# A change to a kernel

A Trainium2 kernel in Tile for eight cores. Each change is traced through the code before it is run; then its result is given, and at the end why.

## The inputs

From the reference program:

~~~python
kernel_name = 'mk_metaformer_d1_conv_nhwc384_1a5eb8'
_drawn_inputs = setup_float32
def setup_float32(seed: int = 0):
    np.random.seed(seed)
    _w = jnp.asarray
    def _rec_inputs():
        import jax
        import jax.numpy as jnp
        _gk = jax.random.key(0)
        x = -0.0005963 + 1.001 * jax.random.normal(jax.random.fold_in(_gk, 1), (8, 32, 32, 384), jnp.float32)
        return x
    x = _rec_inputs()
    def _L0_conv_setup():
        import jax, jax.numpy as jnp
        import numpy as np
        B, H, W, DIM = (8, 32, 32, 384)
        HEAD_DIM = 32
        NUM_HEADS = DIM // HEAD_DIM
        ATTN_DIM = NUM_HEADS * HEAD_DIM
        GP_NUM = 20
        key = jax.random.key(0)
        k1, k2, k3, k4 = jax.random.split(key, 4)
        x = jax.random.normal(k1, (B, H, W, DIM), dtype=jnp.float32)
        W_qkv = jax.random.normal(k2, (DIM, 3 * ATTN_DIM), dtype=jnp.float32) * DIM ** (-0.5)
        gp_w = jax.random.normal(k3, (GP_NUM, DIM), dtype=jnp.float32) * DIM ** (-0.5)
        t_param = jnp.ones((1,), dtype=jnp.float32)
        W_proj = jax.random.normal(k4, (ATTN_DIM, DIM), dtype=jnp.float32) * ATTN_DIM ** (-0.5)
        return {'x': x, 'W_qkv': W_qkv, 'gp_w': gp_w, 't_param': t_param, 'W_proj': W_proj}
    _L0_conv_all = _L0_conv_setup()
    _L0_conv_in = {k: v for k, v in _L0_conv_all.items() if k in ('W_qkv', 'gp_w', 't_param', 'W_proj', )}
    del _L0_conv_all
    def _L0_ffn_setup():
        import jax, jax.numpy as jnp
        import numpy as np
        D_MODEL = 384
        D_FF = 1536
        key = jax.random.key(0)
        k_x, k1, k2, k3, k4 = jax.random.split(key, 5)
        std = 0.02
        return {'x': jax.random.normal(k_x, (16, 2048, D_MODEL), dtype=jnp.float32), 'c_fc_1': std * jax.random.normal(k1, (1536, 32), dtype=jnp.float32), 'c_fc_2': std * jax.random.normal(k2, (1, 12), dtype=jnp.float32), 'c_proj_1': std * jax.random.normal(k3, (32, 1536), dtype=jnp.float32), 'c_proj_2': std * jax.random.normal(k4, (12, 1), dtype=jnp.float32)}
    _L0_ffn_all = _L0_ffn_setup()
    _L0_ffn_in = {k: v for k, v in _L0_ffn_all.items() if k in ('c_fc_1', 'c_fc_2', 'c_proj_1', 'c_proj_2', )}
    del _L0_ffn_all
    return {
        "x": x,
        "L0_conv_W_qkv": _L0_conv_in["W_qkv"],
        "L0_conv_gp_w": _L0_conv_in["gp_w"],
        "L0_conv_t_param": _L0_conv_in["t_param"],
        "L0_conv_W_proj": _L0_conv_in["W_proj"],
        "L0_ffn_c_fc_1": _L0_ffn_in["c_fc_1"],
        "L0_ffn_c_fc_2": _L0_ffn_in["c_fc_2"],
        "L0_ffn_c_proj_1": _L0_ffn_in["c_proj_1"],
        "L0_ffn_c_proj_2": _L0_ffn_in["c_proj_2"],
    }
def setup_float32(seed=0):
    import zlib
    import numpy as np
    out = dict(_drawn_inputs(seed))
    spreads = {}
    factors = {'L0_conv_gp_w': 8.0,
     'L0_ffn_c_fc_1': 8.0,
     'L0_ffn_c_fc_2': 8.0,
     'L0_ffn_c_proj_1': 8.0,
     'L0_ffn_c_proj_2': 8.0}
    for name, (base, spread) in spreads.items():
        noise = np.random.default_rng([zlib.crc32(name.encode()), seed]).standard_normal(out[name].shape)
        drawn = base * np.exp(spread * noise) if base else spread * noise
        out[name] = jnp.asarray(drawn.astype(out[name].dtype))
    for name, factor in factors.items():
        out[name] = (out[name] * factor).astype(out[name].dtype)
    return out
def setup_inputs():
    return {k: jnp.asarray(v).astype(jnp.bfloat16) for k, v in setup_float32(0).items()}
~~~

## The kernel

This version passes the check below.

~~~python
from concourse import bass, mybir
from concourse.masks import make_identity
from concourse.replica_groups import get_cc_xor_peer_info
BF = mybir.dt.bfloat16
F32 = mybir.dt.float32
AF = mybir.ActivationFunctionType
ALU = mybir.AluOpType
AX = mybir.AxisListType
NH = 12
NT = 8
GP = 20
SCALE = 32.0 ** -0.5
LEAD0 = 12
LEAD = 16
RAMP = (1, 9, 17, 25)
EARLY = 8
SEQ = [0, 2, 1, 3, 4, 6, 5, 7, 8, 10, 9, 11]
NDUP = 5
NWARM = 20
NKEEP = 128
PERM = [0, 2, 4, 6, 1, 3, 5, 7]
CHUNKS = [[0], [1], [2, 3], [4, 5], [6, 7]]
def input_shard_spec():
    return {"x": (("core_a", "core_b", "hbm"), None, None, None)}
def kernel(tc, ins, outs):
    nc = tc.nc
    x = ins["x"]
    out = outs[0]
    with tc.sbuf_pool(name="sb", bufs=1) as sb, tc.psum_pool(name="ps", bufs=2) as ps, \
            tc.sbuf_pool(name="wk", bufs=2) as wk:
        epool_cm = tc.sbuf_pool(name="ep", bufs=1)
        ep = epool_cm.__enter__()
        def pst(tag, dt=F32):
            n = 1024 if tag == "g" else 512
            return ps.tile([128, n if dt == F32 else 2 * n], dt, name="ps_" + tag, tag=tag,
                           bufs={"s": 3, "g": 2, "z": 1}[tag])
        xsb = sb.tile([128, NT, 416], BF, name="xsb")
        xv = x[0].rearrange("h w c -> (h w) c").rearrange("(t p) c -> p t c", p=128)
        tp = sb.tile([128, 1], BF, name="tp")
        wx = sb.tile([128, 3, 1184], BF, name="wx")
        gpin = sb.tile([GP, NH, 32], BF, name="gpin")
        wpx = sb.tile([128, 4, 416], BF, name="wpx")
        wpn = sb.tile([128, 3, 416], BF, name="wpn")
        f1 = sb.tile([128, 12, 32], BF, name="f1")
        p1 = sb.tile([32, 1536], BF, name="p1")
        c2 = sb.tile([32, 12], BF, name="c2")
        c2p = sb.tile([128, 12], BF, name="c2p")
        ms = tc.manual_schedule()
        ms.__enter__()
        nc.sync.dma_start(out=xsb[:, 0:2, 0:384], in_=xv[:, 0:2, :])
        nc.scalar.dma_start(out=xsb[:, 2:4, 0:384], in_=xv[:, 2:4, :])
        nc.sync.dma_start(out=xsb[:, 4:6, 0:384], in_=xv[:, 4:6, :])
        nc.scalar.dma_start(out=xsb[:, 6:8, 0:384], in_=xv[:, 6:8, :])
        nc.gpsimd.dma_start(out=tp[:], in_=ins["L0_conv_t_param"][:].unsqueeze(0).broadcast_to([128, 1]))
        nc.scalar.dma_start(out=gpin[:], in_=ins["L0_conv_gp_w"][:, :].flatten().rearrange("(h g d) -> g h d", h=NH, g=GP))
        nc.scalar.dma_start(out=c2[:], in_=ins["L0_ffn_c_fc_2"][:, :].broadcast_to([32, 12]))
        nc.sync.dma_start(out=wx[:, :, 0:1152], in_=ins["L0_conv_W_qkv"].rearrange("(k p) c -> p k c", p=128))
        nc.sync.dma_start(out=c2p[:], in_=ins["L0_ffn_c_proj_2"].rearrange("e o -> o e").broadcast_to([128, 12]))
        nc.sync.dma_start(out=wpn[:, :, 0:384], in_=ins["L0_conv_W_proj"].rearrange("(k p) c -> p k c", p=128))
        def late_loads():
            for q in range(4):
                nc.sync.dma_start(out=wpx[32 * q:32 * q + 32, :, 0:384],
                                  in_=ins["L0_conv_W_proj"][256:384, :].rearrange("(h d) c -> d h c", d=32))
            nc.sync.dma_start(out=f1[:], in_=ins["L0_ffn_c_fc_1"].rearrange("(i p) j -> p i j", p=128))
            nc.sync.dma_start(out=p1[:], in_=ins["L0_ffn_c_proj_1"][:, :])
        ident = sb.tile([128, 128], BF, name="ident")
        make_identity(nc, ident[:])
        mhalf = sb.tile([128, 4], F32, name="mhalf")
        nc.gpsimd.memset(mhalf[:], -0.5)
        mone = sb.tile([128, 4], F32, name="mone")
        nc.gpsimd.memset(mone[:], -1.0)
        ones = sb.tile([128, 32], BF, name="ones")
        nc.vector.memset(ones[:], 1.0)
        bd = sb.tile([128, 3, 4, GP], BF, name="bd")
        nc.vector.memset(bd[:], 0.0)
        gwt = sb.tile([128, NT, NH, 32], BF, name="gwt")
        nc.gpsimd.memset(gwt[:, :, :, GP:32], 0.0)
        gwzt = ep.tile([128, 2, 2, NT, 64], BF, name="gwzt")
        nc.vector.memset(gwzt[:], 0.0)
        epst = sb.tile([128, 1], F32, name="epst")
        nc.vector.memset(epst[:], 1e-6)
        tf = sb.tile([128, 4], F32, name="tf")
        rt = sb.tile([128, 1], F32, name="rt")
        dummy = sb.tile([128, 1], F32, name="dummy")
        nc.scalar.activation(tf[:, 0:1], tp[:], AF.Abs)
        nc.scalar.activation(tf[:, 1:2], tf[:, 0:1], AF.Exp, scale=-1.0)
        nc.scalar.activation(tf[:, 1:2], tf[:, 1:2], AF.Ln, bias=1.0)
        nc.scalar.activation(tf[:, 2:3], tp[:], AF.Relu)
        wz = ep.tile([128, 512], BF, name="wz")
        nc.vector.memset(wz[:], 0.0)
        pw = pst("g")
        def warm(n):
            for i in range(n):
                nc.tensor.matmul(pw[:, 0:512], lhsT=wz[:, 0:128], rhs=wz[:], start=True, stop=True)
        warm(NWARM)
        def warm_z(n):
            p = pst("z")
            for i in range(n):
                nc.tensor.matmul(p[:], lhsT=wz[:, 0:128], rhs=wz[:], start=True, stop=True)
        K1 = sb.tile([32, 32, 12], BF, name="K1")
        K2 = sb.tile([128, 32, 12], BF, name="K2")
        cs = sb.tile([32, 1], F32, name="cs")
        BDP = {}
        def make_bd(part):
            if part == 0:
                pg = BDP["p"] = pst("z", BF)
                for Q in range(3):
                    nc.tensor.transpose(pg[:, Q * 32:Q * 32 + GP],
                                        gpin[:, 4 * Q:4 * Q + 4, :].rearrange("g h d -> g (h d)"), ident[0:GP, 0:GP])
                return
            pg = BDP["p"]
            for j in range(4):
                r = slice(32 * j, 32 * j + 32)
                nc.vector.tensor_copy(bd[r, :, j, :], pg[r, 0:96].rearrange("p (q g) -> p q g", q=3)[:, :, 0:GP])
        def make_k():
            nc.vector.reduce_sum(cs[:], c2[:], axis=AX.X)
            nc.vector.tensor_scalar(cs[:], cs[:], 1.0 / 384.0, None, ALU.mult)
            nc.vector.tensor_scalar(K1[:], K1[:], cs[:], None, ALU.subtract)
        def make_m():
            pm = pst("z", BF)
            for kc in range(3):
                nc.tensor.transpose(pm[:, kc * 32:kc * 32 + 32],
                                    K1[:].rearrange("p j e -> p (j e)")[:, kc * 128:kc * 128 + 128], ident[0:32, 0:32])
            nc.vector.tensor_copy(wx[:, :, 1152:1184], pm[:, 0:96].rearrange("p (k j) -> p k j", k=3))
        mv = sb.tile([128, NT, 2], F32, name="mv")
        rstd = sb.tile([128, NT], F32, name="rstd")
        std = sb.tile([128, NT], F32, name="std")
        xh = sb.tile([128, NT, 384], BF, name="xh")
        xT = sb.tile([128, 3, 1024], BF, name="xT")
        pT = [pst("s", BF) for _ in range(3)]
        def l_stats(t):
            st = wk.tile([128, 6], F32, name="st", bufs=8)
            nc.vector.bn_stats(st[:], xsb[:, t, 0:384])
            return st
        def l_norm(t):
            nc.vector.tensor_scalar(xh[:, t, :], xsb[:, t, 0:384], mv[:, t, 0:1], rstd[:, t:t + 1], ALU.subtract, ALU.mult)
            for kc in range(3):
                nc.tensor.transpose(pT[kc][:, t * 128:(t + 1) * 128], xh[:, t, kc * 128:(kc + 1) * 128], ident[:])
        def l_rstd(a):
            nc.gpsimd.tensor_scalar(rstd[:, a], mv[:, a, 1], 1e-6, None, ALU.add)
            nc.gpsimd.tensor_tensor(rstd[:, a], rstd[:, a], mhalf[:, 0:4], ALU.pow)
        make_bd(0)
        sts = [l_stats(t) for t in range(4)]
        for t in range(4):
            nc.vector.bn_aggr(mv[:, t, :], sts[t][:])
        l_rstd(slice(0, 4))
        sts = [l_stats(t) for t in range(4, 8)]
        for t in range(4):
            nc.vector.bn_aggr(mv[:, 4 + t, :], sts[t][:])
        l_rstd(slice(4, 8))
        nc.gpsimd.affine_select(out=K1[:], in_=c2[:].unsqueeze(1).to_broadcast([32, 32, 12]), pattern=[[-1, 32], [0, 12]],
                                compare_op=ALU.is_equal, fill=0.0, base=0, channel_multiplier=1)
        for t in range(4):
            l_norm(t)
        make_bd(1)
        for t in range(4, 8):
            l_norm(t)
        warm(5)
        nc.scalar.activation(dummy[:], tf[:, 2:3], AF.Exp, scale=-1.0)
        nc.vector.tensor_copy(xT[:, 0, :], pT[0][:])
        nc.scalar.copy(xT[:, 1, :], pT[1][:])
        nc.vector.tensor_copy(xT[:, 2, :], pT[2][:])
        qkT = sb.tile([128, 3328], F32, name="qkT", tag="big", bufs=1)
        qkv_ = qkT[:].bitcast(BF)[:, 0:6144].rearrange("p (q w n) -> p q w n", q=3, w=2)
        qkR = ep.tile([128, 3, 2, 1024], BF, name="qkR")
        def rot_qk(Q):
            for a, b in ((0, 64), (64, 0)):
                nc.sync.dma_start(out=qkR[a:a + 64, Q, :, :], in_=qkv_[b:b + 64, Q, :, :])
        def qk_half(Q, w, half, tag, eng, p=None, po=0):
            if p is None:
                p = pst(tag)
            for kc in range(3):
                nc.tensor.matmul(p[:, po:po + 512], lhsT=wx[:, kc, w * 384 + Q * 128:w * 384 + Q * 128 + 128],
                                 rhs=xT[:, kc, half * 512:half * 512 + 512], start=(kc == 0), stop=(kc == 2))
            d = qkv_[:, Q, w, half * 512:half * 512 + 512]
            if eng == "a":
                nc.scalar.copy(d, p[:, po:po + 512])
            elif eng == "v":
                nc.vector.tensor_copy(d, p[:, po:po + 512])
        def qk_chunk(Q, w, c8):
            p = pst("s")
            for kc in range(3):
                nc.tensor.matmul(p[:, 0:128], lhsT=wx[:, kc, w * 384 + Q * 128:w * 384 + Q * 128 + 128],
                                 rhs=xT[:, kc, c8 * 128:c8 * 128 + 128], start=(kc == 0), stop=(kc == 2))
            nc.scalar.copy(qkv_[:, Q, w, c8 * 128:c8 * 128 + 128], p[:, 0:128])
        E = {}
        Z = {}
        GT = {}
        GZ = {}
        D = {}
        PVP = {}
        VV = {}
        nrm = sb.tile([128, 2, NH * NT], F32, name="nrm")
        rz = nrm[:, 0, :].rearrange("p (h t) -> p h t", h=NH)
        gwT = sb.tile([128, 3, 1024], BF, name="gwT")
        gwR = ep.tile([128, 3, 1024], BF, name="gwR")
        vsb = sb.tile([128, NT, 384], BF, name="vsb")
        outT = sb.tile([128, NH, 256], BF, name="outT")
        def s_half(h, mt, half):
            Q, j = divmod(SEQ[h], 4)
            src = qkv_
            if half == 0:
                E[h, mt] = ep.tile([128, 1024], BF, name="E", tag="E", bufs=29)
            elif h > 0 or mt >= NDUP:
                j = (j + 2) % 4
                src = qkR
            r = slice(32 * j, 32 * j + 32)
            p = pst("s")
            nc.tensor.matmul(p[:], lhsT=src[r, Q, 1, mt * 128:mt * 128 + 128],
                             rhs=src[r, Q, 0, half * 512:half * 512 + 512], start=True, stop=True)
            nc.scalar.activation(E[h, mt][:, half * 512:half * 512 + 512], p[:], AF.Exp, scale=SCALE)
        ZP = {}
        def zp_bank(w):
            if w not in ZP:
                ZP[w] = pst("z")
            return ZP[w]
        FRESH = {}
        def fresh(w):
            f = FRESH.setdefault(w, True)
            FRESH[w] = False
            return f
        def keep_warm(w, n):
            st = FRESH.get(w, True)
            nc.tensor.matmul(zp_bank(w)[:, 0:n], lhsT=wz[:, 0:128], rhs=wz[:, 0:n], start=st, stop=True,
                             skip_group_check=True)
        def z_part(h, mt):
            z = zp_bank(h - 2)
            st = fresh(h - 2)
            for nt in range(NT):
                nc.tensor.matmul(z[:, 256 + nt * 32:288 + nt * 32], lhsT=E[h, mt][:, nt * 128:nt * 128 + 128], rhs=ones[:],
                                 start=(st and nt == 0), stop=(mt == NT - 1), skip_group_check=True)
        def gz_buf(h):
            return gwzt[:, SEQ[h] % 2, (h // 4 * 2 + h % 2) % 2]
        def z_rec(h):
            nc.vector.reciprocal(rz[:, h, :], zp_bank(h - 2)[:, 256:512].rearrange("p (t c) -> p t c", c=32)[:, :, 0])
            o = 32 * (SEQ[h] % 2)
            nc.gpsimd.tensor_tensor(gz_buf(h)[:, :, o:o + GP], gwt[:, :, SEQ[h], 0:GP],
                                    rz[:, h, :].unsqueeze(2).to_broadcast([128, NT, GP]), ALU.mult)
        def z_tr(h, eng="a"):
            p = pst("s", BF)
            hi = SEQ[h] % 4 // 2
            for u in range(4):
                for half in range(2):
                    r = 64 * ((hi + half) % 2)
                    nc.tensor.transpose(p[r:r + 64, u * 128:u * 128 + 128], gz_buf(h)[:, 4 * half + u, :], ident[:],
                                        tile_position=(0, r))
            GT[h] = ep.tile([128, 512], BF, name="gzT", bufs=2)
            if eng == "a":
                nc.scalar.copy(GT[h][:], p[:, 0:512])
            else:
                nc.vector.tensor_copy(GT[h][:], p[:, 0:512])
        def g_half(h, mt, half):
            Q, j = divmod(SEQ[h], 4)
            src = gwT
            if half == 0:
                GZ[h, mt] = pst("g")
            else:
                j = (j + 2) % 4
                src = gwR
            r = slice(32 * j, 32 * j + 32)
            nc.tensor.matmul(GZ[h, mt][:, half * 512:half * 512 + 512], lhsT=src[r, Q, mt * 128:mt * 128 + 128],
                             rhs=GT[h][r, :], start=True, stop=True)
        def ttr(h, mt):
            if mt == 0:
                D[h] = wk.tile([128, NT], F32, name="D", bufs=3)
            e = E[h, mt]
            nc.vector.tensor_tensor_reduce(out=e[:], in0=GZ[h, mt][:], in1=e[:], scale=1.0, scalar=1e-8, op0=ALU.mult,
                                           op1=ALU.add, accum_out=D[h][:, mt:mt + 1])
        def vprep(h, a, b):
            rd = wk.tile([128, NT], F32, name="rd", bufs=3)
            n = b - a
            nc.gpsimd.tensor_tensor(rd[:, 0:n], D[h][:, a:b], mone[:, 0:n], ALU.pow)
            vv = wk.tile([128, 4, 32], BF, name="vv", bufs=3)
            nc.gpsimd.tensor_tensor(vv[:, 0:n, :], vsb[:, a:b, 32 * SEQ[h]:32 * SEQ[h] + 32],
                                    rd[:, 0:n].unsqueeze(2).to_broadcast([128, n, 32]), ALU.mult)
            for m in range(a, b):
                VV[h, m] = vv[:, m - a, :]
        def pv(h, mt):
            z = zp_bank(h)
            st = fresh(h)
            for q in range(4):
                nc.tensor.matmul(z[32 * q:32 * q + 32, 0:256], lhsT=VV[h, mt],
                                 rhs=E[h, mt][:, q * 256:q * 256 + 256], start=st, stop=(mt == NT - 1),
                                 tile_position=(0, 32 * q), skip_group_check=True)
        def pv_evac(h):
            nc.scalar.copy(outT[:, SEQ[h], :], zp_bank(h)[:, 0:256])
        LGE = {}
        def lg_part(Q, half, p=None, po=0, part=3):
            if p is None:
                p = pst("s")
            for u in range(4 if part & 1 else 0):
                t = 4 * half + u
                nc.tensor.matmul(p[:, po + u * 80:po + u * 80 + 80], lhsT=qkv_[:, Q, 0, t * 128:t * 128 + 128],
                                 rhs=bd[:, Q, :, :].rearrange("p j g -> p (j g)"), start=True, stop=True,
                                 skip_group_check=True)
            if not part & 2:
                return
            lg = wk.tile([128, 16, GP], BF, name="lge")
            nc.scalar.activation(lg[:].rearrange("p a g -> p (a g)"), p[:, po:po + 320], AF.Exp, scale=rt[:])
            LGE[Q, half] = lg
        gsum = nrm[:, 1, :].rearrange("p (q f a) -> p q f a", q=3, f=2)
        def lg_norm(Q, half):
            lg = LGE[Q, half]
            s = gsum[:, Q, half, :]
            nc.vector.reduce_sum(s, lg[:], axis=AX.X)
            nc.vector.reciprocal(s, s)
            nc.gpsimd.tensor_tensor(gwt[:, 4 * half:4 * half + 4, 4 * Q:4 * Q + 4, 0:GP],
                                    lg[:].rearrange("p (t j) g -> p t j g", t=4),
                                    s.rearrange("p (t j) -> p t j", t=4).unsqueeze(3).to_broadcast([128, 4, 4, GP]), ALU.mult)
        def lg_tr(Q, eng):
            p = pst("s", BF)
            for t in range(NT):
                nc.tensor.transpose(p[:, t * 128:t * 128 + 128],
                                    gwt[:, t, 4 * Q:4 * Q + 4, :].rearrange("p j g -> p (j g)"), ident[:])
            if eng == "a":
                nc.scalar.copy(gwT[:, Q, :], p[:])
            else:
                nc.vector.tensor_copy(gwT[:, Q, :], p[:])
            for a, b in ((0, 64), (64, 0)):
                nc.sync.dma_start(out=gwR[a:a + 64, Q, :], in_=gwT[b:b + 64, Q, :])
        nc.vector.tensor_tensor(tf[:, 1:2], tf[:, 1:2], tf[:, 2:3], ALU.add)
        nc.vector.reciprocal(rt[:], tf[:, 1:2])
        nc.vector.scalar_tensor_tensor(std[:], mv[:, :, 1], 1e-6, rstd[:], ALU.add, ALU.mult)
        make_k()
        pq = pst("g")
        pk = pst("g")
        qk_half(0, 0, 0, None, "a", pq, 0)
        qk_half(0, 1, 0, None, "v", pk, 0)
        qk_half(0, 0, 1, None, "a", pq, 512)
        qk_half(0, 1, 1, None, "v", pk, 512)
        rot_qk(0)
        late_loads()
        make_m()
        warm_z(3)
        FV = {}
        def f_v(t):
            u = t % 2
            if u == 0:
                FV["p"] = pst("g")
            p = FV["p"]
            for kc in range(3):
                nc.tensor.matmul(p[:, u * 512:u * 512 + 416], lhsT=xT[:, kc, t * 128:t * 128 + 128],
                                 rhs=wx[:, kc, 768:1184], start=(kc == 0), stop=(kc == 2))
            if u == 1:
                pv3 = p[:].rearrange("p (u c) -> p u c", u=2)
                nc.vector.tensor_copy(vsb[:, t - 1:t + 1, :], pv3[:, :, 0:384])
                for v in range(2):
                    nc.vector.tensor_scalar(xsb[:, t - 1 + v, 384:416], pv3[:, v, 384:416], std[:, t - 1 + v:t + v], None,
                                            ALU.mult)
        def f_lg():
            p = pst("g")
            for part in (1, 2):
                for half in range(2):
                    lg_part(0, half, p, 512 * half, part)
        def f_qk(Q, w, half):
            if half == 0:
                FV["qk"] = pst("g")
            p = FV["qk"]
            qk_half(Q, w, half, None, None, p, 512 * half)
            if half == 1:
                nc.vector.tensor_copy(qkv_[:, Q, w, :], p[:])
        fill = {0: [(f_v, 0)], 1: [(f_v, 1)], 2: [(f_lg,)], 3: [(f_v, 2), (lg_norm, 0, 0)], 4: [(f_v, 3), (lg_norm, 0, 1)],
                5: [(f_qk, 1, 0, 0)], 6: [(f_qk, 1, 0, 1), (lg_tr, 0, "v")], 7: [(f_v, 4)], 8: [(f_v, 5)],
                9: [(z_rec, 0), (f_qk, 1, 1, 0)], 10: [(z_tr, 0, "v"), (f_qk, 1, 1, 1), (rot_qk, 1), (f_v, 6)], 11: [(f_v, 7)]}
        for e in range(LEAD0):
            s_half(*divmod(e, NT), 0)
            s_half(*divmod(e, NT), 1)
            if e >= 2 and e - 2 < NT:
                z_part(0, e - 2)
            for f, *ar in fill.get(e, []):
                f(*ar)
        f1T = sb.tile([64, 6, 128], BF, name="f1T")
        p1T = sb.tile([128, 12, 32], BF, name="p1T")
        WPT = wk.tile([128, 3, 384], BF, name="wpT", bufs=1)
        def x_f1():
            p = pst("s", BF)
            for k in range(6):
                nc.tensor.transpose(p[0:64, k * 128:k * 128 + 128], f1[:, 2 * k:2 * k + 2, :].rearrange("p i j -> p (i j)"),
                                    ident[:])
            nc.scalar.copy(f1T[:].rearrange("p k i -> p (k i)"), p[0:64, 0:768])
        def x_p1():
            p = pst("s", BF)
            for i in range(12):
                nc.tensor.transpose(p[:, i * 32:i * 32 + 32], p1[:, i * 128:i * 128 + 128], ident[0:32, 0:32])
            nc.scalar.copy(p1T[:].rearrange("p i j -> p (i j)"), p[:, 0:384])
        def x_wpt(kc):
            p = pst("s", BF)
            for Q in range(3):
                nc.tensor.transpose(p[:, Q * 128:Q * 128 + 128], wpn[:, Q, kc * 128:kc * 128 + 128], ident[:])
            nc.scalar.copy(WPT[:, kc, :], p[:, 0:384])
        def x_wpm():
            p = pst("s")
            for Q in range(2):
                for kc in range(3):
                    nc.tensor.matmul(p[:, Q * 32:Q * 32 + 32], lhsT=WPT[:, kc, 128 * Q:128 * Q + 128], rhs=wx[:, kc, 1152:1184],
                                     start=(Q == 0 and kc == 0), stop=(kc == 2), skip_group_check=True)
            for h in range(4):
                for kc in range(3):
                    for q in range(4):
                        nc.tensor.matmul(p[32 * q:32 * q + 32, 64 + h * 32:96 + h * 32],
                                         lhsT=WPT[:, kc, 256 + 32 * h:288 + 32 * h], rhs=wx[:, kc, 1152:1184],
                                         start=False, stop=(kc == 2), tile_position=(0, 32 * q), skip_group_check=True)
            nc.scalar.copy(wpn[:, 0:2, 384:416], p[:, 0:64].rearrange("p (h j) -> p h j", h=2))
            nc.scalar.copy(wpx[:, :, 384:416], p[:, 64:192].rearrange("p (h j) -> p h j", h=4))
        def x_k2():
            for r in range(4):
                rr = slice(32 * r, 32 * r + 32)
                nc.gpsimd.affine_select(out=K2[rr], in_=c2p[rr].unsqueeze(1).to_broadcast([32, 32, 12]),
                                        pattern=[[-1, 32], [0, 12]], compare_op=ALU.is_equal, fill=0.0, base=0,
                                        channel_multiplier=1)
        t32 = {}
        def x_gelu_table():
            nc.scalar.activation(dummy[:], tf[:, 2:3], AF.Gelu)
        outN = sb.tile([128, 2, 4, 256], BF, name="outN")
        PA = {}
        def x_nat(h):
            Q, j = divmod(SEQ[h], 4)
            for q in range(4):
                nc.sync.dma_start(out=outN[32 * j:32 * j + 32, Q, q, :], in_=outT[32 * q:32 * q + 32, SEQ[h], :])
        def x_proj(t):
            if not t32:
                t32["t"] = sb.tile([128, 3328], F32, name="t32", tag="big", bufs=1)
            p = pst("s")
            for Q in range(2):
                nc.tensor.matmul(p[:, 0:416], lhsT=outN[:, Q, t // 2, (t % 2) * 128:(t % 2) * 128 + 128],
                                 rhs=wpn[:, Q, :], start=(Q == 0), stop=False, skip_group_check=True)
            nc.tensor.matmul(p[:, 0:416], lhsT=ident[:], rhs=xsb[:, t, :], start=False, stop=True, skip_group_check=True)
            nc.scalar.copy(t32["t"][:, t * 416:t * 416 + 416], p[:, 0:416])
        okb = sb.tile([128, 2, 2 * NH * NT], BF, name="okb")
        fsum = sb.tile([1, 1], F32, name="fsum")
        flag = sb.tile([1, 1], mybir.dt.int32, name="flag")
        COND = {}
        def x_range():
            n = nrm[:].rearrange("p a b -> p (a b)")
            nc.gpsimd.tensor_scalar(okb[:, 0, :], n, 2.0 ** -60, None, ALU.is_ge)
            nc.gpsimd.tensor_scalar(okb[:, 1, :], n, 2.0 ** 60, None, ALU.is_le)
            nc.gpsimd.tensor_tensor(okb[:, 0, :], okb[:, 0, :], okb[:, 1, :], ALU.mult)
        def x_flag():
            p = pst("s")
            nc.tensor.matmul(p[0:1, 0:2 * NH * NT], lhsT=ones[:, 0:1], rhs=okb[:, 0, :], start=True, stop=True)
            nc.vector.reduce_sum(fsum[:], p[0:1, 0:2 * NH * NT], axis=AX.X)
            nc.vector.tensor_scalar(flag[:], fsum[:], 128.0 * 2 * NH * NT - 0.5, None, ALU.is_lt)
        def x_cond():
            COND["v"] = nc.values_load(flag[0:1, 0:1],
                                       skip_runtime_bounds_check_because="only a branch condition, never an address")
        extras = {}
        def add(s, f, *a):
            extras.setdefault(s, []).append((f, a))
        for w in range(2):
            for c8 in range(8):
                add(24 + 8 * w + c8, qk_chunk, 2, w, c8)
        add(17, lg_part, 1, 0)
        add(19, lg_part, 1, 1)
        add(20, lg_norm, 1, 0)
        add(21, lg_norm, 1, 1)
        add(24, lg_tr, 1, "v")
        add(39, rot_qk, 2)
        add(41, lg_part, 2, 0)
        add(43, lg_part, 2, 1)
        add(44, lg_norm, 2, 0)
        add(45, lg_norm, 2, 1)
        add(49, lg_tr, 2, "v")
        add(47, x_k2)
        add(52, x_f1)
        add(54, x_p1)
        add(57, x_wpt, 0)
        add(59, x_wpt, 1)
        add(61, x_wpt, 2)
        add(65, x_wpm)
        add(84, x_gelu_table)
        for k in range(4):
            add(88 + 2 * k, x_proj, PERM[k])
        add(86, x_range)
        add(88, x_flag)
        add(91, x_cond)
        NS = NH * NT
        emitted = LEAD0
        hdone = 2 * LEAD0
        zdone = NT - 1
        later = {}
        pvq = {}
        win = {"w": -1, "open": 0, "z": [(1, m) for m in range(NT) if 8 + m > zdone], "p": []}
        def at(s, f, *a):
            later.setdefault(s, []).append((f, a))
        def run(fl):
            for f, a in fl:
                f(*a)
        def window(s, mid):
            w = win["w"]
            if w >= NH or s < win["open"]:
                run(mid)
                return
            zav = [u for u in win["z"] if 8 * u[0] + u[1] <= emitted - 2 or emitted == NS]
            pav = [u for u in win["p"] if pvq.get(u, 1000) <= s]
            rem = len(win["z"]) + len(win["p"])
            left = max(1, 8 * w + 10 - s + 1)
            n = max(2, -(-rem // left)) if w < NH - 1 else 4
            if w < 0:
                n = 3
            first, second = (zav, pav) if len(win["z"]) >= len(win["p"]) else (pav, zav)
            if len(first) < 2 <= len(second):
                first, second = second, first
            take = (first + second)[:n]
            for u in [u for u in take if u in zav]:
                z_part(*u)
                win["z"].remove(u)
            run(mid)
            if take:
                keep_warm(w, NKEEP)
            for u in [u for u in take if u in pav]:
                pv(*u)
                win["p"].remove(u)
            if not win["z"] and not win["p"]:
                if w >= 0:
                    pv_evac(w)
                    if w < 8:
                        at(s + 1, x_nat, w)
                if w + 2 < NH:
                    at(s + 1, z_rec, w + 2)
                    at(s + 2, z_tr, w + 2)
                win["w"] = w = w + 1
                win["open"] = s + 2 if w < NH - 1 else s + 1
                win["z"] = [(w + 2, m) for m in range(NT)] if w + 2 < NH else []
                win["p"] = [(w, m) for m in range(NT)] if w < NH else []
        if True:
            for s in range(NS + 6):
                if s >= NS and win["w"] >= NH:
                    break
                want = min(2 * NS, 2 * (LEAD0 + s + 1) + sum(s >= r for r in RAMP))
                es = list(range(hdone, want))
                hdone = max(hdone, want)
                emitted = hdone // 2
                ev = later.pop(s, [])
                if s < NS:
                    h, mt = divmod(s, NT)
                    for half in range(2):
                        g_half(h, mt, half)
                for e in es:
                    s_half(*divmod(e // 2, NT), e % 2)
                run([x for x in ev if x[0] is z_rec])
                run([x for x in ev if x[0] is z_tr])
                if s < NS:
                    ttr(h, mt)
                    if mt % 2 == 1:
                        vprep(h, mt - 1, mt + 1)
                        for m in (mt - 1, mt):
                            pvq[h, m] = s + (3 if s < NS - 3 else 2)
                window(s, [x for x in ev if x[0] not in (z_rec, z_tr)] + extras.pop(s, []))
        assert not later and not extras, (later, extras)
        epool_cm.__exit__(None, None, None)
        tl = tc.sbuf_pool(name="tl", bufs=1)
        tl_ = tl.__enter__()
        def slow_head(sp, h, oner, gws, gp0):
            r = slice(0, 32)
            r1 = slice(0, 1)
            wst = sp.tile([128, 3, 2, 32], BF, name="wst")
            for w in range(2):
                nc.sync.dma_start(out=wst[:, :, w, :], in_=wx[:, :, bass.ds(h * 32 + w * 384, 32)])
            vst = sp.tile([128, NT, 32], BF, name="vst")
            nc.sync.dma_start(out=vst[:], in_=vsb[:, :, bass.ds(h * 32, 32)])
            gph = sp.tile([32, GP], BF, name="gph")
            nc.sync.dma_start(out=gph[:], in_=gp0[:, bass.ds(h * GP, GP)])
            sqk = sp.tile([32, 2, 1024], BF, name="sqk")
            for w in range(2):
                for half in range(2):
                    p = pst("s")
                    for kc in range(3):
                        nc.tensor.matmul(p[0:32, :], lhsT=wst[:, kc, w, :], rhs=xT[:, kc, half * 512:half * 512 + 512],
                                         start=(kc == 0), stop=(kc == 2))
                    nc.scalar.copy(sqk[:, w, half * 512:half * 512 + 512], p[0:32, :])
            mx = sp.tile([128, NT], F32, name="mx")
            mxb = sp.tile([128, NT], BF, name="mxb")
            for t in range(NT):
                p = pst("g")
                for half in range(2):
                    nc.tensor.matmul(p[:, half * 512:half * 512 + 512], lhsT=sqk[r, 0, t * 128:t * 128 + 128],
                                     rhs=sqk[r, 1, half * 512:half * 512 + 512], start=True, stop=True)
                nc.vector.reduce_max(mx[:, t:t + 1], p[:], axis=AX.X)
            nc.vector.tensor_scalar(mxb[:], mx[:], -1.0, None, ALU.mult)
            p = pst("s", BF)
            for t in range(NT):
                nc.tensor.transpose(p[0:1, t * 128:t * 128 + 128], mxb[:, t:t + 1], ident[:])
            row = sp.tile([1, 1024], BF, name="row")
            nc.scalar.copy(row[:], p[0:1, :])
            e = sp.tile([128, NT, 1024], BF, name="es")
            for mt in range(NT):
                for half in range(2):
                    hs = slice(half * 512, half * 512 + 512)
                    p = pst("s")
                    nc.tensor.matmul(p[:], lhsT=sqk[r, 1, mt * 128:mt * 128 + 128], rhs=sqk[r, 0, hs], start=True, stop=False)
                    nc.tensor.matmul(p[:], lhsT=oner[r1, :], rhs=row[r1, hs], start=False, stop=True)
                    nc.scalar.activation(e[:, mt, hs], p[:], AF.Exp, scale=SCALE)
            z = pst("z")
            for mt in range(NT):
                for nt in range(NT):
                    nc.tensor.matmul(z[:, nt * 32:nt * 32 + 32], lhsT=e[:, mt, nt * 128:nt * 128 + 128], rhs=ones[:],
                                     start=(mt == 0 and nt == 0), stop=(mt == NT - 1), skip_group_check=True)
            rzs = sp.tile([128, NT], F32, name="rzs")
            nc.vector.reciprocal(rzs[:], z[:, 0:256].rearrange("p (t c) -> p t c", c=32)[:, :, 0])
            p = pst("s")
            for t in range(NT):
                nc.tensor.matmul(p[:, t * GP:t * GP + GP], lhsT=sqk[:, 0, t * 128:t * 128 + 128], rhs=gph[:],
                                 start=(t == 0), stop=True, skip_group_check=True)
            pg = p[:, 0:NT * GP].rearrange("p (t g) -> p t g", t=NT)
            mg = sp.tile([128, 2, NT], F32, name="mg")
            lgs = sp.tile([128, NT, GP], F32, name="lgs")
            nc.vector.reduce_max(mg[:, 0, :], pg, axis=AX.X)
            nc.vector.tensor_tensor(lgs[:], pg, mg[:, 0, :].unsqueeze(2).to_broadcast([128, NT, GP]), ALU.subtract)
            nc.scalar.activation(lgs[:], lgs[:], AF.Exp, scale=rt[:])
            nc.vector.reduce_sum(mg[:, 1, :], lgs[:], axis=AX.X)
            nc.vector.reciprocal(mg[:, 1, :], mg[:, 1, :])
            nc.vector.tensor_tensor(gws[:, 0, :, 0:GP], lgs[:], mg[:, 1, :].unsqueeze(2).to_broadcast([128, NT, GP]), ALU.mult)
            nc.vector.tensor_tensor(gws[:, 1, :, 0:GP], gws[:, 0, :, 0:GP], rzs[:].unsqueeze(2).to_broadcast([128, NT, GP]),
                                    ALU.mult)
            gT = sp.tile([32, 2, 1024], BF, name="gT")
            for w in range(2):
                p = pst("s", BF)
                for t in range(NT):
                    nc.tensor.transpose(p[0:32, t * 128:t * 128 + 128], gws[:, w, t, :], ident[:])
                nc.scalar.copy(gT[:, w, :], p[0:32, :])
            d = sp.tile([128, 2, NT], F32, name="ds")
            for mt in range(NT):
                p = pst("g")
                for half in range(2):
                    nc.tensor.matmul(p[:, half * 512:half * 512 + 512], lhsT=gT[:, 0, mt * 128:mt * 128 + 128],
                                     rhs=gT[:, 1, half * 512:half * 512 + 512], start=True, stop=True)
                nc.vector.tensor_tensor_reduce(out=e[:, mt, :], in0=p[:], in1=e[:, mt, :], scale=1.0, scalar=1e-8,
                                               op0=ALU.mult, op1=ALU.add, accum_out=d[:, 0, mt:mt + 1])
            nc.vector.reciprocal(d[:, 1, :], d[:, 0, :])
            vs = sp.tile([128, NT, 32], BF, name="vs")
            nc.vector.tensor_tensor(vs[:], vst[:], d[:, 1, :].unsqueeze(2).to_broadcast([128, NT, 32]),
                                    ALU.mult)
            z = pst("z")
            for mt in range(NT):
                for q in range(4):
                    nc.tensor.matmul(z[32 * q:32 * q + 32, 0:256], lhsT=vs[:, mt, :], rhs=e[:, mt, q * 256:q * 256 + 256],
                                     start=(mt == 0), stop=(mt == NT - 1), tile_position=(0, 32 * q), skip_group_check=True)
            nc.scalar.copy(outT[:, bass.ds(h, 1), :].rearrange("p a n -> p (a n)"), z[:, 0:256])
        with tc.If(COND["v"] != 0):
            with tc.sbuf_pool(name="slow", bufs=1) as sp:
                oner = sp.tile([1, 128], BF, name="oner")
                nc.vector.memset(oner[:], 1.0)
                gws = sp.tile([128, 2, NT, 32], BF, name="gws")
                nc.vector.memset(gws[:], 0.0)
                gp0 = sp.tile([32, NH * GP], BF, name="gp0")
                for j in range(4):
                    nc.sync.dma_start(out=gp0[:].rearrange("p (q j g) -> p q j g", q=3, j=4)[:, :, j, :],
                                      in_=bd[32 * j:32 * j + 32, :, j, :])
                with tc.For_i(0, NH, 1) as h:
                    slow_head(sp, h, oner, gws, gp0)
                for h in range(8):
                    x_nat(h)
                for k in range(4):
                    x_proj(PERM[k])
                x_gelu_table()
        tt = t32["t"]
        mv2 = sb.tile([128, NT, 2], F32, name="mv2")
        rs2 = sb.tile([128, NT], F32, name="rs2")
        yb = sb.tile([128, NT, 2, 32], BF, name="yb")
        yT = sb.tile([64, 1024], BF, name="yT")
        zT = sb.tile([128, 1024], BF, name="zT")
        osb = xh
        outg = tl_.tile([128, 8, NT, 384], BF, name="outg")
        PP = {}
        def t_proj(ks, banks, part=3):
            if ks[0] >= 4 and part & 1:
                for k, bk in zip(ks, banks):
                    t = PERM[k]
                    nc.tensor.matmul(bk, lhsT=ident[:], rhs=xsb[:, t, :], start=True, stop=False, skip_group_check=True)
                    for Q in range(2):
                        nc.tensor.matmul(bk, lhsT=outN[:, Q, t // 2, (t % 2) * 128:(t % 2) * 128 + 128],
                                         rhs=wpn[:, Q, :], start=False, stop=False, skip_group_check=True)
            for h in range(EARLY, NH) if part & 2 else ():
                for k, bk in zip(ks, banks):
                    t = PERM[k]
                    q = t // 2
                    nc.tensor.matmul(bk, lhsT=outT[32 * q:32 * q + 32, SEQ[h], (t % 2) * 128:(t % 2) * 128 + 128],
                                     rhs=wpx[32 * q:32 * q + 32, SEQ[h] - 8, :], start=(h == EARLY and ks[0] < 4),
                                     stop=(h == NH - 1), skip_group_check=True)
            for k, bk in zip(ks, banks):
                PP[k] = bk
        def tvw(k):
            t = PERM[k]
            return tt[:, t * 416:t * 416 + 416]
        def t_add(k):
            if k < 4:
                nc.vector.tensor_tensor(tvw(k), PP[k], tvw(k), ALU.add)
            else:
                nc.scalar.copy(tvw(k), PP[k])
        def t_bn(k):
            st = wk.tile([128, 6], F32, name="st", bufs=8)
            nc.vector.bn_stats(st[:], tvw(k)[:, 0:384])
            nc.vector.bn_aggr(mv2[:, k, :], st[:])
        def t_stat(ks):
            for k in ks:
                t_bn(k)
            a = slice(ks[0], ks[-1] + 1)
            nc.gpsimd.tensor_scalar(rs2[:, a], mv2[:, a, 1], 1e-5, None, ALU.add)
            nc.gpsimd.tensor_tensor(rs2[:, a], rs2[:, a], mhalf[:, 0:len(ks)], ALU.pow)
        I32 = mybir.dt.int32
        nw = sb.tile([128, 3, NT], F32, name="nw")
        def t_rsqrt(a, b):
            v, hv, t, y = nw[:, 0, a:b], nw[:, 1, a:b], nw[:, 2, a:b], rs2[:, a:b]
            nc.vector.tensor_scalar(v, mv2[:, a:b, 1], 1e-5, None, ALU.add)
            nc.vector.tensor_scalar(hv, v, -0.5, None, ALU.mult)
            nc.vector.tensor_scalar(y.bitcast(I32), v.bitcast(I32), 1, None, ALU.logical_shift_right)
            nc.vector.tensor_scalar(y.bitcast(I32), y.bitcast(I32), -1, 0x5F3759DF, ALU.mult, ALU.add)
            for _ in range(3):
                nc.vector.tensor_tensor(t, y, y, ALU.mult)
                nc.vector.tensor_tensor(t, t, hv, ALU.mult)
                nc.vector.scalar_tensor_tensor(y, t, 1.5, y, ALU.add, ALU.mult)
        PY = {}
        def t_ya(ks):
            py = PY[ks[0]] = pst("s", BF)
            for i, k in enumerate(ks):
                nc.vector.tensor_scalar(yb[:, k, :, :], tvw(k)[:, 384:416].unsqueeze(1).to_broadcast([128, 2, 32]),
                                        rs2[:, k:k + 1], None, ALU.mult)
                nc.tensor.transpose(py[0:64, i * 128:i * 128 + 128], yb[:, k, :, :].rearrange("p r j -> p (r j)"), ident[:])
        def t_yb(ks):
            n = len(ks) * 128
            nc.vector.tensor_copy(yT[:, ks[0] * 128:ks[0] * 128 + n], PY[ks[0]][0:64, 0:n])
        FP = {}
        def f_first(ks, u):
            n = len(ks) * 128
            cc_ = slice(ks[0] * 128, ks[0] * 128 + n)
            nb = 3 if len(ks) == 1 else 2
            p = pst("g")
            for b in range(nb):
                for r in range(2):
                    nc.tensor.matmul(p[:, r * 512 + b * n:r * 512 + b * n + n],
                                     lhsT=f1T[32 * r:32 * r + 32, nb * u + b, :], rhs=yT[32 * r:32 * r + 32, cc_],
                                     start=True, stop=True, skip_group_check=True)
            hT = wk.tile([128, 2, 512], BF, name="hT", bufs=3)
            nc.scalar.activation(hT[:, :, 0:nb * n], p[:].rearrange("p (r x) -> p r x", r=2)[:, :, 0:nb * n], AF.Gelu)
            FP[ks[0], u] = hT
        def f_second(ks, u):
            n = len(ks) * 128
            nb = 3 if len(ks) == 1 else 2
            hT = FP.pop((ks[0], u))
            if u == 0:
                FP[ks[0]] = pst("s")
            pz = FP[ks[0]]
            for b in range(nb):
                for r in range(2):
                    cnt = 2 * (nb * u + b) + r
                    w = cnt % 4
                    nc.tensor.matmul(pz[32 * w:32 * w + 32, 0:n], lhsT=p1T[:, cnt, :],
                                     rhs=hT[:, r, b * n:b * n + n], start=(cnt < 4), stop=(cnt >= 8),
                                     tile_position=(0, 32 * w), skip_group_check=True)
        def f_out(ks, tag=None):
            n = len(ks) * 128
            nc.vector.tensor_copy(zT[:, ks[0] * 128:ks[0] * 128 + n], FP[ks[0]][:, 0:n])
            for k in ks:
                po = pst(tag or ("z" if k % 2 else "s"))
                nc.tensor.matmul(po[:, 0:384], lhsT=zT[:, k * 128:k * 128 + 128], rhs=K2[:].rearrange("p j e -> p (j e)"),
                                 start=True, stop=True)
                nc.vector.tensor_tensor(osb[:, k, :], po[:, 0:384], tvw(k)[:, 0:384], ALU.add)
        C0, C1, C2, C3, C4 = CHUNKS
        pa, pb = pst("g"), pst("g")
        t_proj((0, 1, 2, 3), [pa[:, 0:416], pa[:, 512:928], pb[:, 0:416], pb[:, 512:928]])
        t_proj((4, 5), [pst("s")[:, 0:416], pst("s")[:, 0:416]])
        t_add(0)
        t_stat([0])
        t_add(1)
        t_stat([1])
        t_add(4)
        t_add(5)
        t_ya(C0)
        t_add(2)
        t_yb(C0)
        f_first(C0, 0)
        t_stat([2])
        t_ya(C1)
        t_add(3)
        f_first(C0, 1)
        t_yb(C1)
        t_stat([3])
        f_second(C0, 0)
        f_first(C1, 0)
        f_second(C0, 1)
        t_bn(4)
        f_out(C0)
        f_first(C1, 1)
        b67 = [pst("z")[:, 0:416], pst("s")[:, 0:416]]
        t_proj((6, 7), b67, 1)
        t_ya(C2)
        t_yb(C2)
        t_bn(5)
        f_first(C2, 0)
        f_second(C1, 0)
        f_second(C1, 1)
        t_proj((6, 7), b67, 2)
        t_rsqrt(4, 6)
        f_out(C1, "s")
        t_add(6)
        t_add(7)
        t_ya(C3)
        f_first(C2, 1)
        t_yb(C3)
        f_second(C2, 0)
        t_bn(6)
        t_bn(7)
        f_first(C2, 2)
        f_second(C2, 1)
        f_first(C3, 0)
        f_second(C2, 2)
        f_out(C2)
        t_rsqrt(6, 8)
        f_first(C3, 1)
        f_second(C3, 0)
        t_ya(C4)
        t_yb(C4)
        f_first(C3, 2)
        f_second(C3, 1)
        f_first(C4, 0)
        f_second(C3, 2)
        f_out(C3)
        f_first(C4, 1)
        f_second(C4, 0)
        f_first(C4, 2)
        f_second(C4, 1)
        f_second(C4, 2)
        f_out(C4)
        ms.__exit__(None, None, None)
        ov = out.rearrange("b h w c -> b (h w) c").rearrange("b (q two p) c -> b p two q c", p=128, two=2)
        with tc.collective(replica_groups=[list(range(8))], shared_outs=[outg[:]], sems=NT) as cc:
            for arm in tc.SwitchCoreId([mybir.EngineType.Pool, mybir.EngineType.SP]):
                rank = arm.logical % 8
                if rank == 0:
                    cc.wait_entry_barrier(synchronizes=[])
                    for k in range(NT):
                        inc = 0
                        for r in range(1, 8):
                            me = get_cc_xor_peer_info(arm.logical ^ r, r, node_id_4=arm.node_id_4)
                            inc += bin(me.peer_dma_mask).count("1")
                        for ko in ([0, 1] if k == 0 else [k + 1] if k < NT - 1 else []):
                            nc.sync.dma_start(out=ov[0, :, ko // 4, ko % 4, :], in_=osb[:, ko, :])
                        cc.wait_inc(cc.sems[k], inc, acquire=[outg[:, r, k, :] for r in range(1, 8)])
                        nc.sync.dma_start(out=ov[1:8, :, k // 4, k % 4, :].rearrange("b p c -> p b c"), in_=outg[:, 1:8, k, :])
                else:
                    peer = get_cc_xor_peer_info(arm.logical, rank, node_id_4=arm.node_id_4)
                    for k in range(NT):
                        cc.remote_dma(outg[:, rank, k, :], osb[:, k, :], remote_sem=cc.sems[k], pid=peer.peer_pid,
                                      routing_id=peer.peer_routing_id, dma_engine_mask=peer.peer_dma_mask)
        tl.__exit__(None, None, None)
~~~

## The check

Each version is built for the chip and then run in the instruction-level simulator with its race detector on. The run must end, and the outputs must be finite and agree with the reference within bounds. A version can fail by a data race, a semaphore race, a deadlock, NaN or inf, wrong values, a read of memory that it has not written, or a refusal by the build. The simulator fills memory that was never written with NaN and refuses most reads of bytes that still belong to an earlier tile. Tile gives a tile its slot at its first write; tiles of one tag take their slots in the order in which the code first writes them, while other ready work may be reordered; a deadlock over slots is found when the kernel is built.

## Change 1, to the kernel above

~~~diff
--- before.py
+++ after.py
@@ -86,7 +86,7 @@
         nc.scalar.activation(tf[:, 1:2], tf[:, 0:1], AF.Exp, scale=-1.0)
         nc.scalar.activation(tf[:, 1:2], tf[:, 1:2], AF.Ln, bias=1.0)
         nc.scalar.activation(tf[:, 2:3], tp[:], AF.Relu)
-        wz = ep.tile([128, 512], BF, name="wz")
+        wz = sb.tile([128, 512], BF, name="wz")
         nc.vector.memset(wz[:], 0.0)
         pw = pst("g")
         def warm(n):
@@ -507,6 +507,9 @@
             run(mid)
             if take:
                 keep_warm(w, NKEEP)
+            if s == NS - 1 + 2:
+                for _ in range(8):
+                    keep_warm(w, 256)
             for u in [u for u in take if u in pav]:
                 pv(*u)
                 win["p"].remove(u)
@@ -700,15 +703,18 @@
         I32 = mybir.dt.int32
         nw = sb.tile([128, 3, NT], F32, name="nw")
         def t_rsqrt(a, b):
-            v, hv, t, y = nw[:, 0, a:b], nw[:, 1, a:b], nw[:, 2, a:b], rs2[:, a:b]
+            v, hv, y = nw[:, 0, a:b], nw[:, 1, a:b], rs2[:, a:b]
             nc.vector.tensor_scalar(v, mv2[:, a:b, 1], 1e-5, None, ALU.add)
             nc.vector.tensor_scalar(hv, v, -0.5, None, ALU.mult)
             nc.vector.tensor_scalar(y.bitcast(I32), v.bitcast(I32), 1, None, ALU.logical_shift_right)
             nc.vector.tensor_scalar(y.bitcast(I32), y.bitcast(I32), -1, 0x5F3759DF, ALU.mult, ALU.add)
             for _ in range(3):
-                nc.vector.tensor_tensor(t, y, y, ALU.mult)
-                nc.vector.tensor_tensor(t, t, hv, ALU.mult)
-                nc.vector.scalar_tensor_tensor(y, t, 1.5, y, ALU.add, ALU.mult)
+                for k in range(a, b):
+                    nc.vector.scalar_tensor_tensor(nw[:, 2, k:k + 1], rs2[:, k:k + 1], nw[:, 1, k:k + 1], rs2[:, k:k + 1],
+                                                   ALU.mult, ALU.mult)
+                for k in range(a, b):
+                    nc.vector.scalar_tensor_tensor(rs2[:, k:k + 1], nw[:, 2, k:k + 1], 1.5, rs2[:, k:k + 1],
+                                                   ALU.add, ALU.mult)
         PY = {}
         def t_ya(ks):
             py = PY[ks[0]] = pst("s", BF)
@@ -739,6 +745,7 @@
             hT = FP.pop((ks[0], u))
             if u == 0:
                 FP[ks[0]] = pst("s")
+                nc.tensor.matmul(FP[ks[0]][:, 0:512], lhsT=wz[:, 0:128], rhs=wz[:, 0:512], start=True, stop=True)
             pz = FP[ks[0]]
             for b in range(nb):
                 for r in range(2):
@@ -781,34 +788,34 @@
         t_bn(4)
         f_out(C0)
         f_first(C1, 1)
+        t_ya(C2)
+        t_bn(5)
+        t_yb(C2)
+        f_second(C1, 0)
+        f_first(C2, 0)
+        t_rsqrt(4, 6)
+        f_second(C1, 1)
         b67 = [pst("z")[:, 0:416], pst("s")[:, 0:416]]
         t_proj((6, 7), b67, 1)
-        t_ya(C2)
-        t_yb(C2)
-        t_bn(5)
-        f_first(C2, 0)
-        f_second(C1, 0)
-        f_second(C1, 1)
+        f_first(C2, 1)
         t_proj((6, 7), b67, 2)
-        t_rsqrt(4, 6)
         f_out(C1, "s")
+        t_ya(C3)
+        t_yb(C3)
         t_add(6)
         t_add(7)
-        t_ya(C3)
-        f_first(C2, 1)
-        t_yb(C3)
         f_second(C2, 0)
+        f_first(C2, 2)
+        f_second(C2, 1)
         t_bn(6)
         t_bn(7)
-        f_first(C2, 2)
-        f_second(C2, 1)
         f_first(C3, 0)
         f_second(C2, 2)
         f_out(C2)
         t_rsqrt(6, 8)
+        t_ya(C4)
         f_first(C3, 1)
         f_second(C3, 0)
-        t_ya(C4)
         t_yb(C4)
         f_first(C3, 2)
         f_second(C3, 1)
~~~

### Trace

1. Hunks in order.
   - a) `wz` moves from `ep` to `sb`: [128, 512] BF, 1024 B per partition.
   - b) `window` gains, at `s == NS - 1 + 2` (97), eight `keep_warm(w, 256)` on the z bank of `w`.
   - c) `t_rsqrt` loses the name `t`. Its loop body becomes two per-column `scalar_tensor_tensor` passes over `nw[:, 2, k]` and `rs2[:, k]`.
   - d) `f_second` at `u == 0` writes all 512 columns of the new "s" tile with a matmul on `wz`.
   - e) The tail calls are reordered. Tags s (3), g (2), z (1) and `hT` (3) are touched.

2. `wz` lifetime. Hunk d reads `wz` after `epool_cm.__exit__`, where `outg` may take the bytes of `ep`. In `sb` the tile lives to the end. Its only writer is `nc.vector.memset(wz[:], 0.0)`, before every read, under the same name.
   - Space while `ep` is open: sb + ep is unchanged.
   - Space afterwards: `ep` held E 59392 + qkR 12288 + gwR 6144 + gwzt 4096 + gzT 2048 + wz 1024 = 84992 B. `outg` is 49152 B, and the slow pool adds about 30.7 KB (es 16384, sqk 4096, gT 4096, row 2048, the rest small), so about 80 KB.
   - With `wz` outside, `ep` is still 83968 B and remains the larger. The peak does not grow.

3. Window at s = 97. Does `zp_bank(w)` exist, and does the filler spoil PV sums? The last push is h=11, mt=7 at s=95, with `pvq` = 95 + 2 = 97. Window 11 therefore cannot have finished before 97, and w is at most 11 there. Earlier returns (`w >= NH`, `s < win["open"]`) only skip the filler.
   - `keep_warm` writes columns 0:256 of the bank, exactly where `pv` accumulates `z[32q:32q+32, 0:256]`.
   - The operand is all zeros. If pv has already run, FRESH is False, so `start=False`. By the Trainium skill's PSUM page, such a matmul adds where the bit is set and overwrites where it is clear. Zero is added to each sum.
   - If pv has not run, `start=True` writes zeros and leaves FRESH untouched. The first pv then starts again with `start=st` True.
   - The Z half (256:512) is untouched in data. A clear of bits could only happen while FRESH is True, that is, before any z_part or pv of that window, so no partial sum loses its bits.
   - All of these are matmuls on one engine, and the same page says PSUM writes land in issue order. `pv_evac` comes later in the code and depends on the bank.

4. `t_rsqrt` arithmetic. The call form in the kernel is `(out, in0, scalar, in1, op0, op1)`, as in the `std` line.
   - First pass: (y·hv)·y with hv = -0.5v, so t = -0.5·v·y².
   - Second pass: (t + 1.5)·y. This is the old Newton step with one product reassociated.
   - Trips for (4, 6): k = 4, 5 then 4, 5 again, three times. For (6, 8): k = 6, 7.
   - The scalar `nw[:, 1, k:k+1]` is a fp32 [128, 1] operand, which VectorE accepts. All operands are in SBUF from partition 0, so there is no quadrant mismatch.
   - Same-engine read-after-write on a pointer scalar can be stale without a wait, but these are ordinary tile accesses, for which Tile emits the semaphores. `t` has no remaining user.

5. Producer order in the new tail.
   - `t_ya(C2)` (k 2, 3) needs `rs2[2], rs2[3]`: `t_stat([2])` and `t_stat([3])` come earlier. `tvw` there is completed by `t_add(2)` and `t_add(3)`.
   - `t_rsqrt(4, 6)` needs mv2 4 and 5: `t_bn(4)` precedes `f_out(C0)`, and `t_bn(5)` now follows `t_ya(C2)`. Both come before it.
   - `t_ya(C3)` follows `t_rsqrt(4, 6)`. `t_ya(C4)` follows `t_add(6)`, `t_add(7)`, `t_bn(6)`, `t_bn(7)` and `t_rsqrt(6, 8)`.
   - `f_first(C2, 0)` follows `t_yb(C2)`, `f_first(C3, 0)` follows `t_yb(C3)`, and `f_first(C4, 0)` follows `t_yb(C4)`.
   - Each `FP.pop((ks[0], u))` has its `f_first` before it, for C2, C3 and C4 alike.

6. "s" slots, 3. Could a first write wait on a release that sits later on the same engine?
   - `py` C2 takes a slot and is freed by `t_yb(C2)`. FP1 follows (`f_second(C1, 0)`), then the b67 "s" bank at `t_proj(..., 1)`, so two are live.
   - `f_out(C1, "s")`: its `zT` copy frees FP1. Its `po` takes the third slot and is freed by the add on VectorE.
   - `py` C3 takes FP1's slot while b67 is still live, and is freed by `t_yb(C3)`. `t_add(7)` then frees b67.
   - FP2 is followed by `po` for k=2. Later `py` C4 and FP3 are live together (two), then `po` for k=4. FP4 and `po` for k=6 close the tail.
   - At most three are live, and every release depends only on earlier instructions.

7. "z" and "g". The b67 z bank follows `zp_bank(11)`, which `pv_evac` frees. It is freed in turn by `t_add(6)` on ScalarE, which needs `t_proj(..., 2)`, issued earlier. The next z tile is `po` of k=3 in `f_out(C2)`, after `t_add(6)`; `f_out(C1, "s")` stays off z. Each "g" tile is freed by its own Gelu, and the tile two before always has its Gelu earlier on ScalarE.

8. `hT`, 3 slots, freed by `f_second`. In order: C1,1 | free C1,0 | C2,0 | free C1,1 | C2,1 | free C2,0 | C2,2 | free C2,1 | C3,0 | free C2,2 | C3,1 | free C3,0 | C3,2. Never more than two are outstanding when the next is written, so no Gelu waits on a later TensorE instruction. ScalarE order there is Gelu(C2,1), `t_add(6)`, `t_add(7)`, Gelu(C2,2), with no reverse dependence.

9. The warming matmul in `f_second`. Does it leave anything in the sums? It is `start=True, stop=True` over 512 fp32, one bank, into a fresh tile. Then cnt 0 to 3 each carry `start=(cnt < 4)` on their own 32-partition quadrant w, so `first_mm` clears that quadrant's bits and overwrites. Counts 4 to 11 accumulate, and `f_out` reads `0:n`. Its inputs are BF [128,128] and [128,512] in SBUF. It uses full rows, as do the K=128 matmuls after it, so different row tiles never meet in that bank.

10. Weighing. No step leaves an open fault. The riskiest new access is the late read of `wz` after `ep` closes, closed by `wz = sb.tile([128, 512], BF, name="wz")`. The next is the filler over live PV columns, closed by the zero operand with `start=st`. The slot count of the reordered tail is the other place, and it never exceeds the pools. The version is expected to pass.

Verdict before the run: it passes the check (chance of passing: 92 in 100).

### Result

The version passed the check.

## Why change 1 passed

A near version deadlocked:

~~~text
concourse.bass_interp.DeadlockException: Deadlock detected!
Core 0, ins I-3405, BassTilePoolBoundary (release boundary of pool ep) from kernel.py::553 deadlocked waiting for instruction I-3897, InstMatmult from kernel.py::748 to complete in instruction I-3405
Core 0, ins I-3405, BassTilePoolBoundary (release boundary of pool ep) from kernel.py::553 deadlocked waiting for instruction I-4086, InstMatmult from kernel.py::748 to complete in instruction I-3405
Core 0, ins I-3406, BassTilePoolBoundary (alloc boundary of pool tl) from kernel.py::555 deadlocked waiting for instruction I-3405, BassTilePoolBoundary (release boundary of pool ep) from kernel.py::553 to complete in instruction I-3406
[cut]
~~~

From that version to this one:

~~~diff
--- before.py
+++ after.py
@@ -87,5 +87,5 @@
         nc.scalar.activation(tf[:, 1:2], tf[:, 1:2], AF.Ln, bias=1.0)
         nc.scalar.activation(tf[:, 2:3], tp[:], AF.Relu)
-        wz = ep.tile([128, 512], BF, name="wz")
+        wz = sb.tile([128, 512], BF, name="wz")
         nc.vector.memset(wz[:], 0.0)
         pw = pst("g")
~~~

The risk is the new matmul in `f_second`, `nc.tensor.matmul(FP[ks[0]][:, 0:512], lhsT=wz[:, 0:128], rhs=wz[:, 0:512], start=True, stop=True)`. It runs in the tail, after `epool_cm.__exit__(None, None, None)`.

In the near version `wz` is an `ep` tile. The message shows `release boundary of pool ep` waiting for `InstMatmult` I-3897 and I-4086, both from kernel.py::748, which by the hunk header `@@ -739,6 +745,7 @@` is the line of this `wz` read, and `alloc boundary of pool tl` waiting for that release. The release waits for every accessor of the pool's tiles, and here some accessors stand after it in the manual order. Those matmuls need earlier tail work, which likely sits behind the boundary; the closing link of the cycle is cut from the message. The rule is shown by the message, together with Tile's release depending on all accessors of a tile.

`wz = sb.tile([128, 512], BF, name="wz")` puts the tile in a pool whose `with` block encloses the tail, so `ep` closes with no late reader. In the kernel before the change every `wz` read (`warm`, `warm_z`, `keep_warm`) preceded the exit, which protected it there.

The matmul leaves no trace in the sums: it writes zeros, and counts 0 to 3 restart each quadrant with `start=(cnt < 4)`.

On a chip. No chip run of this version is shown, and a pass in the simulator leaves that open.

The trace in hindsight. The forecast was right. Step 2 decided it: it placed the late read after the exit of `ep` and named the `sb` line as what closes it. It framed the danger as bytes that `outg` may take, whereas the near version's run shows a deadlock at the pool's release.

Step 8 holds on a recount: `f_second(C1, 0)` stands before `f_first(C2, 0)`, so only C1,1 is unread when C2,0 is written. At most one `hT` tile is outstanding just before each write and two just after, under `bufs=3`.

Step 7 is inexact in two places that do not change the outcome. `slow_head` writes "z" tiles between `zp_bank(11)` and the b67 bank, and "Each "g" tile is freed by its own Gelu" does not hold for `pa` and `pb`, which `t_add(0)` to `t_add(3)` free.

Step 2's `ep` sum recounts: 59392 + 12288 + 6144 + 4096 + 2048 + 1024 = 84992.

The pass settles, at the build, the slot order of steps 6 to 8 and, in the simulator, the filler of step 3.

To carry over. When a change adds a use of an existing tile later in a manually scheduled Tile kernel, find the pool that owns the tile and check that the pool closes after the new use; a use past the exit can deadlock at the release boundary.
